# A change to a kernel

A Trainium2 kernel in Tile for eight cores. Each change is traced through the code before it is run; then its result is given, and at the end why.

## The inputs

From the reference program:

~~~python
kernel_name = 'mk_seq_postln_d1_jaxref_r4_3dbb13'
~~~

The reference program's inputs, by name, type and shape, before any split over the cores:

~~~text
L0_attn_u: bfloat16 [2, 2048, 256]
L0_attn_in_proj_w: bfloat16 [256, 1288]
L0_attn_conv_weight: bfloat16 [768, 1, 4]
L0_attn_conv_bias: bfloat16 [768]
L0_attn_dt_bias: bfloat16 [8]
L0_attn_A_log: bfloat16 [8]
L0_attn_D_param: bfloat16 [8]
L0_attn_norm_weight: bfloat16 [512]
L0_attn_out_proj_w: bfloat16 [512, 256]
L0_ffn_Wr: bfloat16 [256, 8]
L0_ffn_W1: bfloat16 [8, 256, 1024]
L0_ffn_b1: bfloat16 [8, 1024]
L0_ffn_W2: bfloat16 [8, 1024, 256]
L0_ffn_b2: bfloat16 [8, 256]
~~~

## The kernel

This version passes the check below. Parts that the changes do not touch are left out, as marked.

~~~python
import concourse.bass as bass
from concourse import mybir
from concourse.libnrt import PhysicalAddress, get_dma_mask_from_physical, logical_to_physical_core_id
from concourse.kernels.custom_comms.operand import DstId, remote_transfer
BF = mybir.dt.bfloat16
F32 = mybir.dt.float32
I16 = mybir.dt.int16
ACT = mybir.ActivationFunctionType
ALU = mybir.AluOpType
AX = mybir.AxisListType
NT = 4
H = 8
E = 8
CAP = 64
LIMIT = 64
NP = 4
EPS = 1e-5
def input_shard_spec():
    return {"L0_attn_u": ("core_a", ("core_b", "hbm"), None)}
def route(arm, dst_rank):
    base = arm.logical - arm.logical % 8
    pd = logical_to_physical_core_id(base + dst_rank, arm.node_id_4, trn_type="TRN2")
    pa = PhysicalAddress.from_phys(pd)
    return DstId(rid=pa.rid, pnc=pa.pnc), get_dma_mask_from_physical(arm.pa.phys, pd)
def pick(mask, taken, n):
    eng = [e for e in range(16) if (mask & ~taken) >> e & 1][:n]
    assert len(eng) == n
    return sum(1 << e for e in eng)
def kernel(tc, ins, outs):
# ... lines 30 to 34 left out
    V, S, G, T = nc.vector, nc.scalar, nc.gpsimd, nc.tensor
    def after(later, earlier, sync=False):
        cls = mybir.DependencyClass.Sync if sync else mybir.DependencyClass.NoSync
        tc.add_manual_dep(later.ins, earlier.ins.name, mybir.DependencyInfo(cls, mybir.DependencyReason.DATA), reason="order")
    from contextlib import ExitStack
    with ExitStack() as top:
        sb = top.enter_context(tc.sbuf_pool(name="sb", bufs=1))
        ps = top.enter_context(tc.psum_pool(name="ps", bufs=4))
        def pa(shape, dt, name):
            return ps.tile(shape, dt, name=name, tag="a", bufs=2)
        def ph_(shape, dt, name):
            return ps.tile(shape, dt, name=name, tag="h", bufs=2)
        def py_(shape, dt, name):
            return ps.tile(shape, dt, name=name, tag="y", bufs=2)
        def pc_(i, shape, dt, name):
            return ps.tile(shape, dt, name=name, tag=f"c{i}", bufs=1)
        turn = [0]
        def pn(shape, dt, name):
            i = turn[0] % 6
            turn[0] += 1
            return (ph_, py_, lambda *x: pc_(0, *x), ph_, py_, lambda *x: pc_(1, *x))[i](shape, dt, name)
        inbox = sb.tile([128, 3, 512], BF, name="inbox")
        tin = sb.tile([128, 2, 4], F32, name="tin")
        halo = sb.tile([3, 256], BF, name="halo")
        every = sb.tile([128, 8, 1024], BF, name="every")
        cc = top.enter_context(tc.collective(replica_groups=[list(range(8))],
                                             shared_outs=[inbox[:], tin[:], halo[:], every[:]], sems=6))
        ut = sb.tile([128, NT, 256], BF, name="ut")
        nc.sync.dma_start(out=ut[:], in_=u.rearrange("b (t p) d -> p (b t) d", p=128))
        w_in = sb.tile([128, 2, 1288], BF, name="w_in", tag="w_in")
        winr = win.rearrange("(k p) c -> p k c", p=128)
        nc.scalar.dma_start(out=w_in[:, :, 512:1288], in_=winr[:, :, 512:1288])
        dtb = sb.tile([128, H], BF, name="dtb")
        nc.sync.dma_start(out=dtb[:], in_=ins["L0_attn_dt_bias"][:].partition_broadcast(128))
        alog = sb.tile([128, H], BF, name="alog")
        nc.sync.dma_start(out=alog[:], in_=ins["L0_attn_A_log"][:].partition_broadcast(128))
        cw = sb.tile([128, 6, 4], BF, name="cw")
        nc.sync.dma_start(out=cw[:], in_=ins["L0_attn_conv_weight"].rearrange("(c p) o k -> p c (o k)", p=128))
        cb_bf = sb.tile([128, 6], BF, name="cb_bf")
        nc.sync.dma_start(out=cb_bf[:], in_=ins["L0_attn_conv_bias"].rearrange("(c p) -> p c", p=128),)
        wr = sb.tile([128, 2, E + 1], BF, name="wr")
# ... lines 76 to 78 left out
        dcol = sb.tile([128, 4], BF, name="dcol")
# ... lines 80 to 82 left out
        w_out = sb.tile([128, 4, 256], BF, name="w_out")
        nc.sync.dma_start(out=w_out[:], in_=wout.rearrange("(c p) d -> p c d", p=128))
        nw = sb.tile([128, 4], BF, name="nw")
        nc.sync.dma_start(out=nw[:], in_=ins["L0_attn_norm_weight"].rearrange("(c p) -> p c", p=128))
        b1r = sb.tile([64, 128], BF, name="b1r")
        nc.sync.dma_start(out=b1r[:], in_=ins["L0_ffn_b1"].rearrange("e (ft f) -> (e ft) f", f=128))
        b2 = sb.tile([E, 256], BF, name="b2")
        nc.sync.dma_start(out=b2[:], in_=ins["L0_ffn_b2"][:, :])
        w1 = sb.tile([128, E, 2, 1024], BF, name="w1")
        w2 = sb.tile([128, E, 8, 256], BF, name="w2")
        def load_w(i, behind=None):
            e = i // 2
            if i % 2 == 0:
                d = nc.sync.dma_start(out=w1[:, e], in_=W1d[e].rearrange("(k p) f -> p k f", p=128))
            else:
                d = nc.sync.dma_start(out=w2[:, e], in_=W2d[e].rearrange("(ft p) d -> p ft d", p=128))
            if behind is not None:
                after(d, behind, sync=True)
        for i in range(4):
            load_w(i)
        ones = sb.tile([128, 512], BF, name="ones")
        V.memset(ones[:], 1.0)
        zer = sb.tile([128, 512], BF, name="zer")
        V.memset(zer[:], 0.0)
        ident = sb.tile([128, 128], BF, name="ident")
        G.affine_select(out=ident[:], in_=ones[:, 0:128], pattern=[[-1, 128]], compare_op=ALU.is_equal, fill=0.0, base=0, channel_multiplier=1)
        le = sb.tile([128, 128], BF, name="le")
        G.affine_select(out=le[:], in_=ones[:, 0:128], pattern=[[1, 128]], compare_op=ALU.is_ge, fill=0.0, base=0, channel_multiplier=-1)
        gt = sb.tile([128, 128], BF, name="gt")
        G.affine_select(out=gt[:], in_=ones[:, 0:128], pattern=[[-1, 128]], compare_op=ALU.is_gt, fill=0.0, base=0, channel_multiplier=1)
        S.preload_act_table_set("natural_log_exp_and_others")
        pw = pa([128, 512], F32, "pw")
        for i in range(9):
            T.matmul(pw[:], lhsT=ones[:, 0:128], rhs=ones[:], start=True, stop=True)
        for arm in tc.SwitchCoreId([mybir.EngineType.Pool], n=512):
            r = arm.logical % 8
            q = r % 4
            dst, mask = route(arm, r - q + (q + 1) % 4)
            cc.remote_dma_fused([remote_transfer(dst_ids=[dst], dma_engine_mask=pick(mask, 0, 1), remote_sem=cc.sems[0].sem,
                                                 src=ut[125:128, NT - 1, :] if q < 3 else zer[0:3, 0:256], dst=halo[:])])
        cc.wait_inc(cc.sems[0], 1, acquire=[halo[:]])
        dgs = sb.tile([128, 3072], BF, name="dgs", tag="dgs")[:].rearrange("p (c i j) -> p c i j", c=6, i=4)
# ... lines 125 to 127 left out
        uT = sb.tile([128, 2, 515], BF, name="uT")
        for k in range(2):
            p = pa([128, 512], BF, "puT")
            for t in range(NT):
                T.transpose(p[:, t * 128:(t + 1) * 128], ut[:, t, k * 128:(k + 1) * 128], ident[:])
            if k == 0:
                V.tensor_copy(uT[:, k, 3:515], p[:])
            else:
                S.copy(uT[:, k, 3:515], p[:])
        xpre = sb.tile([128, 6, 515], BF, name="xpre", tag="xpre")
        xs = sb.tile([128, 6, 512], BF, name="xs")
        order = [4, 5, 0, 1, 2, 3]
        pdt = pa([128, NT, H], F32, "pdt")
        for t in range(NT):
            for k in range(2):
                T.matmul(pdt[:, t, :], lhsT=uT[:, k, 3 + t * 128:3 + (t + 1) * 128], rhs=w_in[:, k, 1280:1288], start=(k == 0), stop=(k == 1))
        sm = lambda nm: sb.tile([128, NT, H], F32, name=nm)
# ... lines 145 to 147 left out
        aexp = sb.tile([128, H], F32, name="aexp")
        S.activation(out=aexp[:], in_=alog[:], func=ACT.Exp)
        S.activation(out=eu[:], in_=nab[:], func=ACT.Exp)
        V.tensor_scalar(out=wv[:], in0=eu[:], scalar1=1.0, scalar2=None, op0=ALU.add)
        S.activation(out=lnw[:], in_=wv[:], func=ACT.Ln)
# ... lines 153 to 160 left out
        dAb = sb.tile([128, 2, NT, H], BF, name="dAb")
# ... lines 162 to 164 left out
        for i, ct in enumerate(order):
# ... lines 166 to 168 left out
            if i % 3 == 2:
                V.tensor_copy(xpre[:, ct, 3:515], p[:])
            else:
                S.copy(xpre[:, ct, 3:515], p[:])
        won = sb.tile([128, 4, 272], BF, name="won")
        woT = sb.tile([128, 2, 512], BF, name="woT", tag="woT")
        for k in range(2):
            p = pn([128, 512], BF, "pwo")
            for ct in range(4):
                T.transpose(p[:, ct * 128:(ct + 1) * 128], w_out[:, ct, k * 128:(k + 1) * 128], ident[:])
            S.copy(woT[:, k, :], p[:])
        ph = pa([128, 2, 4], BF, "ph")
        for k in range(2):
            T.transpose(ph[:, k, 0:3], halo[:, k * 128:(k + 1) * 128], ident[0:3, 0:3])
        V.tensor_copy(uT[:, :, 0:3], ph[:, :, 0:3])
        p3 = pa([128, 6, 4], F32, "p3")
        for ct2 in range(6):
            for k in range(2):
                p3_i = T.matmul(p3[:, ct2, 0:3], lhsT=w_in[:, k, 512 + ct2 * 128:512 + (ct2 + 1) * 128], rhs=uT[:, k, 0:3], start=(k == 0), stop=(k == 1))
        V.tensor_copy(xpre[:, :, 0:3], p3[:, :, 0:3])
        prv = pa([128, 3, NT, H], F32, "prv")
        for j, lhs in enumerate((ones[:, 0:128], gt[:], le[:])):
            for hl in range(2):
                a = T.matmul(prv[:, j].rearrange("p t h -> p (t h)"), lhsT=lhs, rhs=dAb[:, hl].rearrange("p t h -> p (t h)"), start=(hl == 0), stop=(hl == 1))
                after(a, p3_i)
        tt = sb.tile([128, 9, 4], F32, name="tt")
# ... lines 195 to 198 left out
        tmsg = sb.tile([128, 4], F32, name="tmsg")
# ... lines 200 to 202 left out
        nwf = sb.tile([128, 4], F32, name="nwf")
        late = V.tensor_copy(nwf[:], nw[:])
        after(late, dA_i)
        ww = sb.tile([128, 4, E], F32, name="ww")
        uwr = sb.tile([128, NT, E], F32, name="uwr")
        swr = sb.tile([128, E], F32, name="swr")
        def router_weights(behind):
            a = G.tensor_scalar(out=swr[:], in0=ww9[:, 4, 0:E], scalar1=-1.0 / 256, scalar2=None, op0=ALU.mult)
            after(a, behind)
            sw4 = swr[:].unsqueeze(1).to_broadcast([128, 4, E])
            G.tensor_tensor(out=ww[:], in0=ww9[:, 0:4, E:E + 1].to_broadcast([128, 4, E]), in1=sw4, op=ALU.mult)
            G.tensor_tensor(out=ww[:], in0=ww[:], in1=ww9[:, 0:4, 0:E], op=ALU.add)
            G.tensor_tensor(out=ww[:], in0=ww[:], in1=nwf[:].unsqueeze(2).to_broadcast([128, 4, E]), op=ALU.mult)
            G.tensor_copy(won[:, :, 256:264], ww[:])
            G.tensor_tensor(out=won[:, :, 264:272], in0=ww[:], in1=won[:, :, 256:264], op=ALU.subtract)
            G.tensor_tensor(out=uwr[:], in0=u9[:, :, E:E + 1].to_broadcast([128, NT, E]), in1=sw4, op=ALU.mult)
            G.tensor_tensor(out=uwr[:], in0=uwr[:], in1=u9[:, :, 0:E], op=ALU.add)
        mhalf = sb.tile([128, 4], F32, name="mhalf")
        V.memset(mhalf[:], -0.5)
        rank = sb.tile([128, E], F32, name="rank")
        G.iota(rank[:], pattern=[[-1, E]], base=E, channel_multiplier=0, allow_small_or_imprecise_dtypes=True)
        lt = sb.tile([128, 128], BF, name="lt")
        G.affine_select(out=lt[:], in_=ones[:, 0:128], pattern=[[1, 128]], compare_op=ALU.is_gt, fill=0.0, base=0, channel_multiplier=-1)
        iot = sb.tile([128, 512], I16, name="iot")
        G.iota(iot[:], pattern=[[1, 512]], base=0, channel_multiplier=0)
        sbase = sb.tile([128, E], BF, name="sbase")
        G.iota(sbase[:], pattern=[[1, E]], base=0, channel_multiplier=0, allow_small_or_imprecise_dtypes=True)
        late = V.tensor_scalar(out=sbase[:], in0=sbase[:], scalar1=CAP / 128.0, scalar2=None, op0=ALU.mult)
        after(late, dA_i)
        for arm in tc.SwitchCoreId([mybir.EngineType.Pool], n=512):
            r = arm.logical % 8
            q = r % 4
            trs, taken = [], 0
            for k in range(2):
# ... lines 237 to 239 left out
                trs.append(remote_transfer(dst_ids=[dst], dma_engine_mask=m, remote_sem=cc.sems[4].sem,
                                           src=tmsg[:] if q + k + 1 < 4 else zer[:, 0:8].bitcast(F32), dst=tin[:, k, :]))
            cc.remote_dma_fused(trs)
        cc.wait_inc(cc.sems[4], 2, acquire=[tin[:]])
        rev, ecs, wst = (sm(n) for n in ("rev", "ecs", "wst"))
        tde = sb.tile([128, 9, 4], F32, name="tde")
        S.activation(out=rev[:], in_=prv[:, 1], func=ACT.Exp)
# ... lines 247 to 250 left out
        cb = sb.tile([128, 6], F32, name="cb")
        late = V.tensor_copy(cb[:], cb_bf[:])
        after(late, wst_i)
        cwf = sb.tile([128, 4], F32, name="cwf")
        late = V.tensor_copy(cwf[:], cw[:, 3, :])
        after(late, dA_i)
        acc = sb.tile([128, 512], F32, name="acc", tag="M2")
# ... lines 258 to 262 left out
        for c in range(NT):
            Al = sb.tile([128, H, 128], BF, name="Al", tag=f"Al{c}")
# ... lines 265 to 269 left out
        econ = sb.tile([128, 16], F32, name="econ")
        V.memset(econ[:], 2.718281828459045)
        tix = sb.tile([128, 2, 4], F32, name="tix")
# ... lines 273 to 276 left out
        tie = sb.tile([128, 2, 4], F32, name="tie")
        G.tensor_tensor(out=tie[:].rearrange("p k c -> p (k c)"), in0=econ[:, 0:8], in1=tix[:].rearrange("p k c -> p (k c)"), op=ALU.pow)
        din = sb.tile([128, 8, 128], BF, name="din")
        G.affine_select(out=din[:], in_=tie[:].rearrange("p k c -> p (k c)").unsqueeze(2).to_broadcast([128, 8, 128]), pattern=[[0, 8], [-1, 128]],
                        compare_op=ALU.is_equal, fill=0.0, base=0, channel_multiplier=1)
        ddk = sb.tile([128, 6, 4, 128], BF, name="ddk", tag="ddk")
        xt = sb.tile([128, NT, 512], BF, name="xt", tag="xt")
        xdt = sb.tile([128, NT, 512], BF, name="xdt")
        xw = sb.tile([128, NT, 512], BF, name="xw", tag="xw")
        Bt = sb.tile([128, NT, 128], BF, name="Bt")
        SlT = sb.tile([128, 3, 4, 128], BF, name="SlT", tag="SlT")
        Sbf = sb.tile([128, NT, 512], BF, name="Sbf", tag="Sbf")
        msg = sb.tile([128, 4, 128], BF, name="msg")
        gz = sb.tile([128, NT, 512], BF, name="gz")
        with tc.manual_schedule(engines={mybir.EngineType.PE, mybir.EngineType.Activation, mybir.EngineType.DVE}):
            def silu(ct, src, cols=slice(0, 512)):
                a = S.activation(out=xs[:, ct, cols], in_=src, func=ACT.Silu, bias=cb[:, ct:ct + 1])
                after(a, last_exp)
            def conv(ct, cols=(0, 512)):
                p = pn([128, 512], F32, "pcv")
                lo, hi = cols
                for i in range(4):
                    T.matmul(p[:, 0:hi - lo], lhsT=dgs[:, ct, i, :], rhs=xpre[:, ct, lo + i:hi + i], start=(i == 0), stop=(i == 3))
                silu(ct, p[:, 0:hi - lo], slice(lo, hi))
            def diagonals(groups):
                for j in groups:
                    for ct in range(4):
                        V.tensor_scalar(out=ddk[:, j, ct, :], in0=ident[:], scalar1=tde[:, j + 1, ct:ct + 1], scalar2=None, op0=ALU.mult)
# ... lines 305 to 311 left out
            conv(2, (256, 512))
            pb = pa([128, NT, 128], BF, "pb")
            for c in range(NT):
                T.transpose(pb[:, c, :], xs[:, 4, c * 128:(c + 1) * 128], ident[:])
            V.tensor_copy(Bt[:], pb[:])
            pg = pa([128, NT, 128], F32, "pg")
            for c in range(NT):
                T.matmul(pg[:, c, :], lhsT=xs[:, 4, c * 128:(c + 1) * 128], rhs=xs[:, 5, c * 128:(c + 1) * 128], start=True, stop=True)
            Gm = sb.tile([128, NT, 128], BF, name="Gm")
# ... lines 321 to 323 left out
            def tokx(c):
                p = pxs[c] = pn([128, H, 64], BF, "pxT")
                for ct in range(4):
                    T.transpose(p[:, 2 * ct:2 * ct + 2, :].rearrange("p h q -> p (h q)"), xs[:, ct, c * 128:(c + 1) * 128], ident[:])
                last_xw[0] = V.tensor_tensor(out=xw[:, c].rearrange("p (h q) -> p h q", h=H), in0=p[:], in1=wst[:, c].unsqueeze(2).to_broadcast([128, H, 64]), op=ALU.mult)
            def plain(c, copy=S.copy):
                copy(xt[:, c], pxs[c][:].rearrange("p h q -> p (h q)"))
            def local(c):
                p = pn([128, 4, 128], F32, "pslT")
                for ct in range(4):
                    T.matmul(p[:, ct, :], lhsT=xw[:, c, ct * 128:(ct + 1) * 128], rhs=Bt[:, c, :], start=True, stop=True)
                S.copy(SlT[:, c], p[:])
            def zmul(c):
                p = pn([128, 512], F32, "pz")
                for k in range(2):
                    T.matmul(p[:], lhsT=uT[:, k, 3 + c * 128:3 + (c + 1) * 128], rhs=w_in[:, k, 0:512], start=(k == 0), stop=(k == 1))
                return p
# ... lines 341 to 343 left out
            local(0)
            pe = pa([128, 4, 128], F32, "pend")
            pel = {0: 5, 1: 4, 2: 2}
            fin = lambda c: [T.matmul(pe[:, ct, :], lhsT=ddk[:, pel[c], ct, :], rhs=SlT[:, c, ct, :], start=(c == 0 and ct == 0), stop=False, skip_group_check=True) for ct in range(4)]
            local(1)
            plain(1)
# ... lines 350 to 354 left out
            for ct in range(4):
                T.matmul(pe[:, ct, :], lhsT=ddk[:, pel[2], ct, :], rhs=SlT[:, 2, ct, :], start=False, stop=True, skip_group_check=True)
            S.copy(msg[:], pe[:])
            zs_ = [zmul(c) for c in range(2)]
            for c in range(NT):
                last_silu = S.activation(out=gz[:, c, :], in_=zs_[c][:], func=ACT.Silu)
                if c == 1:
                    pww = pa([128, 5, E + 1], F32, "pww")
                    for ct in range(4):
                        for k in range(2):
# ... lines 365 to 367 left out
                    ww9 = sb.tile([128, 5, E + 1], F32, name="ww9")
                    S.copy(ww9[:], pww[:])
                    pu = pa([128, NT, E + 1], F32, "pu")
                    for t in range(NT):
                        for k in range(2):
                            T.matmul(pu[:, t, :], lhsT=uT[:, k, 3 + t * 128:3 + (t + 1) * 128], rhs=wr[:, k, :], start=(k == 0), stop=(k == 1))
                    u9 = sb.tile([128, NT, E + 1], F32, name="u9")
                    S.copy(u9[:], pu[:])
                    b1T = sb.tile([128, 64], F32, name="b1T")
                    pb1 = pa([128, 64], BF, "pb1")
                    T.transpose(pb1[:], b1r[:], ident[0:64, 0:64])
                    S.copy(b1T[:], pb1[:])
                    zs_ += [zmul(2), zmul(3)]
            plain(2, V.tensor_copy)
            plain(3, V.tensor_copy)
            pSs = {}
            def home(c, behind=None):
                p = pSs[c] = pc_(c % 2, [128, 4, 128], F32, "pS")
                for ct in range(4 if c else 0):
                    T.matmul(p[:, ct, :], lhsT=Bt[:, c - 1, :], rhs=xw[:, c - 1, ct * 128:(ct + 1) * 128], start=(ct == 0), stop=False, skip_group_check=True)
                    for c2 in range(c - 1):
                        j = {(0, 2): 0, (1, 3): 1, (0, 3): 3}[(c2, c)]
                        T.matmul(p[:, ct, :], lhsT=SlT[:, c2, ct, :], rhs=ddk[:, j, ct, :], start=False, stop=False, skip_group_check=True)
            home(0)
            home(1)
        dn01 = sb.tile([128, 3072], BF, name="dn01", tag="dgs")[:].rearrange("p (q n) -> p q n", q=24)
        dn = [dn01[:, 0:12], dn01[:, 12:16], dn01[:, 16:20]]
        ecx = sb.tile([128, 3, 4], F32, name="ecx")
        merged = sb.tile([128, 512], BF, name="merged")
        part = sb.tile([128, 2, 512], BF, name="part")
        G.tensor_copy(ecx[:, 0], tde[:, 0])
        last_ecx = G.tensor_tensor(out=ecx[:, 1:3], in0=tie[:], in1=tde[:, 0].unsqueeze(1).to_broadcast([128, 2, 4]), op=ALU.mult)
        def far(i, j):
            for ct in range(4):
                V.tensor_scalar(out=dn[i][:, ct], in0=ident[:], scalar1=tde[:, j, ct:ct + 1], scalar2=None, op0=ALU.mult)
        with tc.manual_schedule(engines={mybir.EngineType.DVE}):
            for q in range(12):
                V.tensor_scalar(out=dn[0][:, q], in0=ident[:], scalar1=ecx[:, q // 4, q % 4:q % 4 + 1], scalar2=None, op0=ALU.mult)
# ... lines 406 to 411 left out
        ddg = sb.tile([128, 4, 128], BF, name="ddg")
        G.affine_select(out=ddg[:], in_=dcol[:].unsqueeze(2).to_broadcast([128, 4, 128]), pattern=[[0, 4], [-1, 128]],
                        compare_op=ALU.is_equal, fill=0.0, base=0, channel_multiplier=1)
        y0 = sb.tile([128, NT, 512], BF, name="y0", tag="y0")
# ... lines 416 to 419 left out
        def decay(c):
            L = Ls[c] = sb.tile([128, H, 128], BF, name="L", tag=f"L{c}")
            for g in range(2):
                p = ph_([128, 4, 128], F32, "pseg")
                for h4 in range(4):
                    T.matmul(p[:, h4, :], lhsT=Als[c][:, g * 4 + h4, :], rhs=le[:], start=True, stop=True)
                a = S.activation(out=L[:, g * 4:(g + 1) * 4, :], in_=p[:], func=ACT.Exp)
                after(a, last_silu)
                last_L[0] = a
        def masked(c, eng):
            M = Ms[c] = sb.tile([128, H, 128], BF, name="M", tag=f"M{c}")
            eng.tensor_tensor(out=M[:], in0=Ls[c][:], in1=Gm[:, c].unsqueeze(1).to_broadcast([128, H, 128]), op=ALU.mult)
        def xdts(c):
            return G.tensor_tensor(out=h8(xdt[:, c]), in0=h8(xt[:, c]), in1=hb(dt[:, c]), op=ALU.mult)
        def within(c, behind=None):
            cs = slice(c * 128, (c + 1) * 128)
            y = Ys[c] = py_([128, 512], F32, "Y")
            for ct in range(4):
                T.matmul(y[:, ct * 128:(ct + 1) * 128], lhsT=xs[:, ct, cs], rhs=ddg[:, ct, :], start=(ct == 0), stop=False, skip_group_check=True)
            for h in range(H):
                a = T.matmul(y[:, h * 64:(h + 1) * 64], lhsT=Ms[c][:, h, :], rhs=xdt[:, c, h * 64:(h + 1) * 64], start=False, stop=False, skip_group_check=True)
                if h == 0 and behind is not None:
                    after(a, behind)
        def merge():
            q4 = lambda ap: ap.rearrange("p (c n) -> p c n", c=4)
            for k in range(2):
                G.tensor_tensor(out=q4(part[:, k]), in0=q4(inbox[:, k + 1]), in1=tie[:, k].unsqueeze(2).to_broadcast([128, 4, 128]), op=ALU.mult)
            G.tensor_tensor(out=merged[:], in0=part[:, 0], in1=part[:, 1], op=ALU.add)
            G.tensor_tensor(out=merged[:], in0=merged[:], in1=inbox[:, 0], op=ALU.add)
        def arrive(c):
            p = pSs[c]
            for ct in range(4):
                cs = slice(ct * 128, (ct + 1) * 128)
                if c >= 2:
                    T.matmul(p[:, ct, :], lhsT=merged[:, cs], rhs=dn[c - 1][:, ct], start=False, stop=True, skip_group_check=True)
                for k in range(0 if c >= 2 else 3):
                    d = dn[0][:, 4 * k + ct, :] if c else (din[:, (k - 1) * 4 + ct, :] if k else ident[:])
                    T.matmul(p[:, ct, :], lhsT=inbox[:, k, cs], rhs=d, start=(c == 0 and ct == 0 and k == 0), stop=(k == 2), skip_group_check=True)
        def keep(c, copy):
            copy(Sbf[:, c], pSs[c][:].rearrange("p c n -> p (c n)"))
        def before(c):
            yos[c] = (pa if c < 2 else ph_)([128, 512], F32, "yo")
            T.matmul(yos[c][:], lhsT=xs[:, 5, c * 128:(c + 1) * 128], rhs=Sbf[:, c], start=True, stop=True)
        def scaled_before(c):
            V.tensor_tensor(out=h8(y0[:, c]), in0=h8(yos[c][:]), in1=hb(ecs[:, c]), op=ALU.mult)
        def close(c):
            T.matmul(Ys[c][:], lhsT=ident[:], rhs=y0[:, c], start=False, stop=True, skip_group_check=True)
        def gated(c):
            V.tensor_tensor(out=yg[:, c, 0:512], in0=Ys[c][:], in1=gz[:, c], op=ALU.mult)
        xdts(0)
        xdts(1)
        for arm in tc.SwitchCoreId([mybir.EngineType.Pool], n=512):
            r = arm.logical % 8
            q = r % 4
            trs, taken = [], 0
            for k in range(3):
# ... lines 476 to 478 left out
                trs.append(remote_transfer(dst_ids=[dst], dma_engine_mask=m, remote_sem=cc.sems[1].sem,
                                           src=msg[:].rearrange("p c n -> p (c n)") if q + k + 1 < 4 else zer[:], dst=inbox[:, k, :]))
            cc.remote_dma_fused(trs)
        cc.wait_inc(cc.sems[1], 15, acquire=[inbox[:]])
        xdts(2)
        last_xdt = xdts(3)
        mark = sb.tile([128, 8], BF, name="mark")
# ... lines 486 to 489 left out
        yg = sb.tile([128, 6, 515], BF, name="yg", tag="xpre")
        def idle(n):
            p = pa([128, 512], F32, "pw")
            for i in range(n):
                T.matmul(p[:], lhsT=ones[:, 0:128], rhs=ones[:], start=True, stop=True)
        with tc.manual_schedule(engines={mybir.EngineType.PE, mybir.EngineType.Activation, mybir.EngineType.DVE}):
            decay(0)
            arrive(0)
            keep(0, V.tensor_copy)
            decay(1)
            arrive(1)
            keep(1, S.copy)
            before(0)
            masked(0, V)
# ... lines 504 to 515 left out
        ygT = sb.tile([128, 2, 1288], BF, name="ygT", tag="w_in")[:].rearrange("p a b -> p (a b)")[:, 0:2048].rearrange("p (t c n) -> p t c n", t=NT, c=4)
        x1 = sb.tile([128, NT, 256], F32, name="x1", tag="xt")
        x1h = sb.tile([128, NT, 256], BF, name="x1h", tag="woT")
        f1 = lambda nm, *d: sb.tile([128, *d], F32, name=nm)
        ss, rinv, nmr, nm2, mx, zs, pmax, sx, slot = (f1(n, NT) for n in ("ss", "rinv", "nmr", "nm2", "mx", "zs", "pmax", "sx", "slot"))
        mv = f1("mv", NT, 2)
        lg, df, ex, sc, tmp = (f1(n, NT, E) for n in ("lg", "df", "ex", "sc", "tmp"))
        oh = sb.tile([128, NT, E], BF, name="oh")
        sqj, sqv = (sb.tile([128, 512], BF, name=n) for n in ("sqj", "sqv"))
        P = [sb.tile([128, 2, 512], BF, name="P", tag=f"Al{i}") for i in range(2)]
        PT = [sb.tile([128, NP, 256], BF, name="PT", tag=f"M{i}") for i in range(2)]
        xe = sb.tile([128, 3072], BF, name="xe", tag="dgs")[:, 0:2048].rearrange("p (k e a s) -> p k e a s", k=2, e=E, a=2)
        last_po = [None]
        def busy(n, behind):
            p = ph_([128, 512], F32, "pw")
            for i in range(n):
                a = T.matmul(p[:], lhsT=ones[:, 0:128], rhs=ones[:], start=True, stop=True)
                after(a, behind, sync=(i == 0))
                after(a, last_po[0])
        def chain(hf):
# ... lines 536 to 539 left out
            for c in (2 * hf, 2 * hf + 1):
                pt = (pa if hf else ph_)([128, 4, 128], BF, "ptT")
                for ct in range(4):
                    T.transpose(pt[:, ct, :], yg[:, c, ct * 128:(ct + 1) * 128], ident[:])
                a = S.copy(ygT[:, c], pt[:])
                if c % 2 == 0:
                    S.activation(out=sqj[:], in_=yg[:, c, 0:512], func=ACT.Square, accum_out=ss[:, c:c + 1])
                else:
                    V.scalar_tensor_tensor(out=sqv[:], in0=yg[:, c, 0:512], scalar=1.0, in1=yg[:, c, 0:512], op0=ALU.mult, op1=ALU.mult, accum_out=ss[:, c:c + 1])
            V.tensor_scalar(out=rinv[:, hs], in0=ss[:, hs], scalar1=1.0 / 512, scalar2=EPS, op0=ALU.mult, op1=ALU.add)
# ... lines 550 to 554 left out
            for c in (2 * hf, 2 * hf + 1):
                po = pa([128, 272], F32, "po")
                pos.append(po)
                for ct in range(4):
                    T.matmul(po[:, 0:264], lhsT=ygT[:, c, ct], rhs=won[:, ct, 0:264], start=(ct == 0), stop=False, skip_group_check=True)
                    last_po[0] = T.matmul(po[:, 256:264], lhsT=ygT[:, c, ct], rhs=won[:, ct, 264:272], start=False, stop=(ct == 3), skip_group_check=True)
            if hf == 0:
                decay(3)
                b = S.preload_act_table_set("gelu_and_others")
                if b is not None:
                    after(b, last_L[0])
            def projected(c):
                po = pos[c % 2]
                r = sb.tile([128, 256], F32, name="r", tag=f"r{c}")
                rs.append(r)
                V.scalar_tensor_tensor(out=lg[:, c, :], in0=po[:, 256:264], scalar=rinv[:, c:c + 1], in1=uwr[:, c, :], op0=ALU.mult, op1=ALU.add)
                return V.scalar_tensor_tensor(out=r[:], in0=po[:, 0:256], scalar=rinv[:, c:c + 1], in1=ut[:, c, :], op0=ALU.mult, op1=ALU.add)
            def stats(c):
                st = sb.tile([128, 6], F32, name="st", tag=f"st{c}")
                V.bn_stats(out=st[:], in_=rs[c % 2][:])
                return st
            c0, c1 = 2 * hf, 2 * hf + 1
            projected(c0)
            st0 = stats(c0)
            projected(c1)
            V.tensor_reduce(out=mx[:, hs], in_=lg[:, hs], axis=AX.X, op=ALU.max)
            V.bn_aggr(out=mv[:, c0, :], in_=st0[:])
            for c in (c0, c1):
                V.scalar_tensor_tensor(out=sc[:, c], in0=lg[:, c], scalar=mx[:, c:c + 1], in1=rank[:], op0=ALU.is_equal, op1=ALU.mult)
            st1 = stats(c1)
            V.tensor_reduce(out=sx[:, hs], in_=sc[:, hs], axis=AX.X, op=ALU.max)
            V.bn_aggr(out=mv[:, c1, :], in_=st1[:])
            a = V.tensor_tensor(out=oh[:, hs], in0=sc[:, hs], in1=B3(sx[:, hs]), op=ALU.is_equal)
            V.tensor_scalar(out=mv[:, hs, 1], in0=mv[:, hs, 1], scalar1=EPS, scalar2=None, op0=ALU.add)
            V.tensor_scalar(out=nmr[:, hs], in0=mv[:, hs, 0], scalar1=-1.0, scalar2=None, op0=ALU.mult)
            G.tensor_tensor(out=mv[:, hs, 1], in0=mv[:, hs, 1], in1=mhalf[:, 0:2], op=ALU.pow)
            G.tensor_tensor(out=nmr[:, hs], in0=nmr[:, hs], in1=mv[:, hs, 1], op=ALU.mult)
            if hf == 0:
                home(2)
                arrive(2)
                keep(2, S.copy)
                within(2)
            yield
            ppos = pa([128, 2, E], F32, "ppos")
            T.matmul(ppos[:, 0, :], lhsT=ones[:, 0:128], rhs=sbase[:], start=True, stop=False, skip_group_check=True)
            T.matmul(ppos[:, 1, :], lhsT=ones[:, 0:128], rhs=sbase[:], start=False, stop=False, skip_group_check=True)
            T.matmul(ppos[:, 0, :], lhsT=lt[:], rhs=oh[:, 2 * hf, :], start=False, stop=False, skip_group_check=True)
            T.matmul(ppos[:, 1, :], lhsT=ones[:, 0:128], rhs=oh[:, 2 * hf, :], start=False, stop=False, skip_group_check=True)
            b = T.matmul(ppos[:, 1, :], lhsT=lt[:], rhs=oh[:, 2 * hf + 1, :], start=False, stop=True, skip_group_check=True)
            if hf == 0:
                home(3)
                arrive(3)
                before(2)
            V.tensor_tensor(out=tmp[:, hs], in0=ppos[:], in1=oh[:, hs], op=ALU.mult)
            V.tensor_reduce(out=slot[:, hs], in_=tmp[:, hs], axis=AX.X, op=ALU.add)
            for j in range(2):
                t = 2 * hf + j
                V.tensor_scalar(out=P[hf][:, j, :], in0=iot[:], scalar1=slot[:, t:t + 1], scalar2=None, op0=ALU.is_equal)
            S.activation(out=x1h[:, c0, :], in_=rs[0][:], func=ACT.Identity, scale=mv[:, c0, 1:2], bias=nmr[:, c0:c0 + 1])
            V.tensor_scalar(out=x1h[:, c1, :], in0=rs[1][:], scalar1=mv[:, c1, 1:2], scalar2=nmr[:, c1:c1 + 1], op0=ALU.mult, op1=ALU.add)
            if hf == 0:
                masked(3, V)
            for j in range(2):
                c = 2 * hf + j
                G.tensor_scalar(out=x1[:, c, :], in0=rs[j][:], scalar1=mv[:, c, 1:2], scalar2=nmr[:, c:c + 1], op0=ALU.mult, op1=ALU.add)
            yield
        def prob(hf):
            hs = slice(2 * hf, 2 * hf + 2)
            V.tensor_tensor(out=df[:, hs], in0=lg[:, hs], in1=mx[:, hs].unsqueeze(2).to_broadcast([128, 2, E]), op=ALU.subtract)
            V.tensor_tensor(out=df[:, hs], in0=df[:, hs], in1=mv[:, hs, 1].unsqueeze(2).to_broadcast([128, 2, E]), op=ALU.mult)
            a = S.activation(out=ex[:, hs], in_=df[:, hs], func=ACT.Tanh, scale=0.5)
            after(a, last_L[0])
            V.tensor_scalar(out=sc[:, hs], in0=ex[:, hs], scalar1=-1.0, scalar2=1.0, op0=ALU.mult, op1=ALU.add)
            V.reciprocal(out=sc[:, hs], in_=sc[:, hs])
            V.scalar_tensor_tensor(out=ex[:, hs], in0=ex[:, hs], scalar=1.0, in1=sc[:, hs], op0=ALU.add, op1=ALU.mult)
            V.tensor_reduce(out=zs[:, hs], in_=ex[:, hs], axis=AX.X, op=ALU.add)
            V.reciprocal(out=pmax[:, hs], in_=zs[:, hs])
        def gather(hf):
            for k in range(2):
                p = pa([128, 512], F32, "pgx")
                for j in range(2):
                    a = T.matmul(p[:], lhsT=x1h[:, 2 * hf + j, k * 128:(k + 1) * 128], rhs=P[hf][:, j, :], start=(j == 0), stop=(j == 1))
                (V.tensor_copy if k == 0 and hf == 1 else S.copy)(xe[:, k, :, hf, :], p[:].rearrange("p (e s) -> p e s", e=E))
            return a
        ohT = [sb.tile([E, 2, 128], BF, name="ohT", tag=f"ohT{i}") for i in range(2)]
        def turned(hf):
            p = (ph_ if hf else lambda *x: pc_(1, *x))([E, 2, 128], BF, "poh")
            for j in range(2):
                T.transpose(p[:, j, :], oh[:, 2 * hf + j, :], ident[:])
            S.copy(ohT[hf][:], p[:])
            for j in range(2):
                p = pa([128, NP, 128], BF, "pPT")
                for i in range(NP):
                    T.transpose(p[:, i, :], P[hf][:, j, i * 128:(i + 1) * 128], ident[:])
                V.tensor_copy(PT[hf][:, :, j * 128:(j + 1) * 128], p[:])
        pcs = [None, None]
        most = sb.tile([128, 2], F32, name="most")
        many = sb.tile([128, 1], mybir.dt.int32, name="many")
        def crowd():
            p = pa([128, 2, E], F32, "pcrowd")
            for hf in range(2):
                for j in range(2):
                    T.matmul(p[:, hf], lhsT=ones[:, 0:128], rhs=oh[:, 2 * hf + j, :], start=(j == 0), stop=(j == 1))
            V.tensor_reduce(out=most[:, 0:1], in_=p[:].rearrange("p a e -> p (a e)"), axis=AX.X, op=ALU.max)
            V.tensor_scalar(out=many[:], in0=most[:, 0:1], scalar1=float(LIMIT), scalar2=None, op0=ALU.is_gt)
        def loaded():
            return nc.values_load(many[0:1, 0:1], min_val=0, max_val=1, skip_runtime_bounds_check_because="it is the result of a comparison")
        def dense():
            xT = sb.tile([128, 6, 4, 128], BF, name="xT", tag="ddk")[:].rearrange("p a b c -> p (a b c)")[:, 0:1024].rearrange("p (k n) -> p k n", k=2)
            hd = sb.tile([128, 6, 515], BF, name="hd", tag="xpre")[:].rearrange("p a b -> p (a b)")[:, 0:2048].rearrange("p (f n) -> p f n", f=4)
            wgt = sb.tile([128, E, NT], F32, name="wgt")
            V.tensor_tensor(out=wgt[:].rearrange("p e t -> p t e"), in0=oh[:], in1=pmax[:].unsqueeze(2).to_broadcast([128, NT, E]), op=ALU.mult)
            for k in range(2):
                p = pa([128, 512], BF, "pxe")
                for t in range(NT):
                    T.transpose(p[:, t * 128:(t + 1) * 128], x1h[:, t, k * 128:(k + 1) * 128], ident[:])
                S.copy(xT[:, k, :], p[:])
            b1h = b1T[:].rearrange("p (e f) -> p e f", e=E)
            with tc.For_i(0, E, 1) as i:
                for h in range(2):
                    for f in range(4):
                        p = pa([128, 512], F32, "pud")
                        ft = 4 * h + f
                        for k in range(2):
                            T.matmul(p[:], lhsT=w1[:, bass.ds(i, 1), k, ft * 128:(ft + 1) * 128].rearrange("p o j -> p (o j)"), rhs=xT[:, k, :], start=(k == 0), stop=(k == 1))
                        S.activation(out=hd[:, f, :], in_=p[:], func=ACT.Gelu, bias=b1h[:, bass.ds(i, 1), ft])
                    for hf in range(2):
                        p = py_([128, 2, 256], F32, "pdd")
                        for j in range(2):
                            t = 2 * hf + j
                            for f in range(4):
                                T.matmul(p[:, j, :], lhsT=hd[:, f, t * 128:(t + 1) * 128], rhs=w2[:, bass.ds(i, 1), 4 * h + f, :].rearrange("p o d -> p (o d)"), start=(f == 0), stop=(f == 3))
                        for j in range(2):
                            t = 2 * hf + j
                            V.scalar_tensor_tensor(out=x1[:, t, :], in0=p[:, j, :], scalar=wgt[:, bass.ds(i, 1), t], in1=x1[:, t, :], op0=ALU.mult, op1=ALU.add)
            for hf in range(2):
                p = py_([128, 2, 256], F32, "pdb")
                for j in range(2):
                    T.matmul(p[:, j, :], lhsT=ohT[hf][:, j, :], rhs=b2[:], start=True, stop=True)
                for j in range(2):
                    t = 2 * hf + j
                    V.scalar_tensor_tensor(out=x1[:, t, :], in0=p[:, j, :], scalar=pmax[:, t:t + 1], in1=x1[:, t, :], op0=ALU.mult, op1=ALU.add)
            V.tensor_scalar(out=pmax[:], in0=pmax[:], scalar1=0.0, scalar2=None, op0=ALU.mult)
        steps = [(e, (hf,)) for hf in range(2) for e in range(E)]
        hTs, yts, yes = {}, {}, {}
        units = [0]
        def unit(e, hfs, fts, on_pe):
            u = units[0]
            units[0] += 1
            nf, w = len(fts), CAP * len(hfs)
            f0 = e * 8 + fts[0]
            p = (pa if u > 4 and u % 2 == 0 else ph_)([128, nf, w], F32, "ph")
            if on_pe:
                T.matmul(p[:], lhsT=b1r[:], rhs=ident[0:64, f0:f0 + nf].unsqueeze(2).to_broadcast([64, nf, w]), start=True, stop=False, skip_group_check=True)
            for i, ft in enumerate(fts):
                for k in range(2):
                    rhs = xe[:, k, e].rearrange("p a s -> p (a s)") if len(hfs) == 2 else xe[:, k, e, hfs[0], :]
                    T.matmul(p[:, i, :], lhsT=w1[:, e, k, ft * 128:(ft + 1) * 128], rhs=rhs, start=(not on_pe and k == 0), stop=(k == 1 and (i == nf - 1 or not on_pe)), skip_group_check=True)
            src = p
            if not on_pe:
                src = sb.tile([128, nf, w], F32, name="hb", tag=f"L{2 + u % 2}")
                V.tensor_tensor(out=src[:], in0=p[:], in1=b1T[:, f0:f0 + nf].unsqueeze(2).to_broadcast([128, nf, w]), op=ALU.add)
            hT = sb.tile([128, nf, w], BF, name="hT", tag=f"hT{u % 4}")
            a = S.activation(out=hT[:], in_=src[:], func=ACT.Gelu)
            after(a, last_L[0])
            return [hT[:, i, :] for i in range(nf)]
        def up(n):
            e, hfs = steps[n]
            on_pe = n < 4 or n == len(steps) - 1
            if len(hfs) == 1:
                hTs[n] = unit(e, hfs, range(8), on_pe)
            else:
                hTs[n] = unit(e, hfs, range(4), on_pe) + unit(e, hfs, range(4, 8), on_pe)
        def down(n):
            e, hfs = steps[n]
            na, i, j = len(hfs), n // 2, n % 2
            if j == 0:
                yts[i] = py_([128, 512], F32, "pyt")
            y2 = yts[i][:, 0:256 * na].rearrange("p (k e s) -> p k e s", k=2, e=2)
            for k in range(2):
                for ft in range(8):
                    T.matmul(y2[:, k, j, :], lhsT=w2[:, e, ft, k * 128:(k + 1) * 128], rhs=hTs[n][ft], start=(ft == 0), stop=(ft == 7), skip_group_check=True)
            if j == 1:
                yT = yes[i] = sb.tile([128, 1024], BF, name="yT", tag=f"L{i % 2}")[:, 0:256 * na].rearrange("p (k a e s) -> p k a e s", k=2, a=na, e=2)
                if na == 1:
                    (V.tensor_copy if hfs[0] else S.copy)(yT[:, :, 0], y2)
                else:
                    for k in range(2):
                        V.tensor_copy(yT[:, k].rearrange("p a e s -> p e a s"), y2[:, k].rearrange("p e (a s) -> p e a s", a=2))
        def flip(i):
            hfs = steps[2 * i][1]
            na = len(hfs)
            tr = yts[i][:, 256:384].bitcast(BF) if na == 1 else py_([128, 512], BF, "ptr")[:]
            for a in range(na):
                for k in range(2):
                    T.transpose(tr[:, (2 * a + k) * 128:(2 * a + k + 1) * 128], yes[i][:, k, a].rearrange("p e s -> p (e s)"), ident[:])
            ye = sb.tile([128, 1024], BF, name="ye", tag=f"M{2 + i % 2}")
            S.copy(ye[:, 0:256 * na], tr)
            yes[i] = {hf: ye[:, 256 * a:256 * (a + 1)] for a, hf in enumerate(hfs)}
        def combine(i):
            e, hfs = steps[2 * i]
            for hf in hfs:
                first, last = i % NP == 0, i % NP == NP - 1
                if first:
                    pcs[hf] = pc_(hf, [128, 2, 256], F32, "pc")
                    for j in range(2):
                        T.matmul(pcs[hf][:, j, :], lhsT=ohT[hf][:, j, :], rhs=b2[:], start=(j == 0), stop=False, skip_group_check=True)
                for j in range(2):
                    T.matmul(pcs[hf][:, j, :], lhsT=PT[hf][:, e // 2, j * 128:(j + 1) * 128], rhs=yes[i][hf], start=False, stop=last, skip_group_check=True)
        ot = every[:, 0].rearrange("p (t d) -> p t d", t=NT)
        mv2 = sb.tile([128, NT, 2], F32, name="mv2")
        def final(ts):
            vs = {}
            def total(t):
                v = vs[t] = sb.tile([128, 256], F32, name="v", tag=f"r{t}")
                V.scalar_tensor_tensor(out=v[:], in0=pcs[t // 2][:, t % 2, :], scalar=pmax[:, t:t + 1], in1=x1[:, t, :], op0=ALU.mult, op1=ALU.add)
            def stats(t):
                st = vs[t, 0] = sb.tile([128, 6], F32, name="st2", tag=f"st{t}")
                V.bn_stats(out=st[:], in_=vs[t][:])
            def spread(t):
                V.bn_aggr(out=mv2[:, t, :], in_=vs[t, 0][:])
                V.tensor_scalar(out=mv2[:, t, 1:2], in0=mv2[:, t, 1:2], scalar1=EPS, scalar2=None, op0=ALU.add)
                G.tensor_tensor(out=mv2[:, t, 1:2], in0=mv2[:, t, 1:2], in1=mhalf[:, 0:1], op=ALU.pow)
            def scaled(t):
                V.tensor_scalar(out=ot[:, t, :], in0=vs[t][:], scalar1=mv2[:, t, 0:1], scalar2=mv2[:, t, 1:2], op0=ALU.subtract, op1=ALU.mult)
            t, t2 = ts
            with tc.manual_schedule(engines={mybir.EngineType.DVE}):
                total(t)
                stats(t)
                spread(t)
                total(t2)
                stats(t2)
                scaled(t)
                spread(t2)
                scaled(t2)
        o = out[:, :, :].rearrange("b (q t p) d -> p (b q) t d", p=128, t=NT)
        ev = every[:].rearrange("p r (t d) -> p r t d", t=NT)
        def collect(ts, sem, engs):
            n = len(ts)
            cols = slice(ts[0] * 256, (ts[0] + n) * 256)
            for arm in tc.SwitchCoreId(engs, n=512):
                r = arm.logical % 8
                dst, mask = route(arm, 0)
                if r > 0:
                    cc.remote_dma_fused([remote_transfer(dst_ids=[dst], dma_engine_mask=mask, remote_sem=cc.sems[sem].sem,
                                                         src=ot[:, ts[0]:ts[0] + n, :].rearrange("p t d -> p (t d)"), dst=every[:, r, cols])])
                else:
                    k = 0
                    for r2 in range(1, 8):
                        ps2 = logical_to_physical_core_id(arm.logical + r2, arm.node_id_4, trn_type="TRN2")
                        k += bin(get_dma_mask_from_physical(ps2, arm.pa.phys)).count("1")
                    cc.wait_inc(cc.sems[sem], k, acquire=[every[:, 1:8, cols]])
                    for t in ts:
                        nc.sync.dma_start(out=o[:, :, t], in_=ev[:, :, t])
        with tc.manual_schedule(engines={mybir.EngineType.PE, mybir.EngineType.DVE}):
            for _ in chain(0):
                pass
            scaled_before(2)
            gather(0)
            keep(3, S.copy)
            before(3)
            close(2)
            gated(2)
            scaled_before(3)
            within(3)
            up(0)
            close(3)
            gated(3)
            second = chain(1)
            next(second)
            up(1)
            turned(0)
            down(0)
            next(second)
            up(2)
            down(1)
            up(3)
            flip(0)
            down(2)
            next(second)
            combine(0)
            down(3)
            gather(1)
            flip(1)
            prob(0)
            combine(1)
            crowd()
        ns = len(steps)
        for n in range(4, ns + 2):
            if n < ns:
                up(n)
            if n >= 7 and n % 2 == 1:
                flip((n - 3) // 2)
            if 5 <= n <= ns:
                down(n - 1)
            if n >= 7 and n % 2 == 1:
                combine((n - 3) // 2)
            if n == 6:
                turned(1)
                prob(1)
            if n == 7:
                full = loaded()
            if n == 9:
                with tc.If(full > 0):
                    dense()
                final((0, 1))
            if n == 11:
                collect((0, 1), 2, [mybir.EngineType.Pool, mybir.EngineType.SP])
        final((2, 3))
        collect((2,), 3, [mybir.EngineType.Pool, mybir.EngineType.SP])
        collect((3,), 5, [mybir.EngineType.Pool, mybir.EngineType.SP])
~~~

## The check

Each version is built for the chip and then run in the instruction-level simulator with its race detector on. The run must end, and the outputs must be finite and agree with the reference within bounds. A version can fail by a data race, a semaphore race, a deadlock, NaN or inf, wrong values, a read of memory that it has not written, or a refusal by the build. The simulator fills memory that was never written with NaN and refuses most reads of bytes that still belong to an earlier tile. Tile gives a tile its slot at its first write; tiles of one tag take their slots in the order in which the code first writes them, while other ready work may be reordered; a deadlock over slots is found when the kernel is built. The race detector takes semaphore waits and drains, with what follows from them, as order. Queue order serves between TensorE's matmuls and transposes, except in the row-tile case below; on another engine it does not order a compute instruction's write after an earlier compute instruction's read, whatever the distance. It also counts as data races, when nothing orders them, two engines on one PSUM bank and 32-partition quadrant, reads included; two matmuls from different row tiles of one tiling mode into one bank and quadrant; and two Pool instructions in which different Q7 cores both read or both write the same 16 partitions, the cores being counted from each operand's start partition. A wait on an engine's compute instruction covers its earlier compute instructions. Most reads of SBUF or PSUM bytes last written under another tensor's name are refused, padding included.

## Change 1, to the kernel above

~~~diff
--- before.py
+++ after.py
@@ -664,22 +664,24 @@
             hd = sb.tile([128, 6, 515], BF, name="hd", tag="xpre")[:].rearrange("p a b -> p (a b)")[:, 0:2048].rearrange("p (f n) -> p f n", f=4)
             wgt = sb.tile([128, E, NT], F32, name="wgt")
             V.tensor_tensor(out=wgt[:].rearrange("p e t -> p t e"), in0=oh[:], in1=pmax[:].unsqueeze(2).to_broadcast([128, NT, E]), op=ALU.mult)
+            pu = pa([128, 512], F32, "pud")
+            pd = py_([128, 2, 256], F32, "pdd")
             for k in range(2):
-                p = pa([128, 512], BF, "pxe")
+                p = pu[:, 0:256].bitcast(BF)
                 for t in range(NT):
                     T.transpose(p[:, t * 128:(t + 1) * 128], x1h[:, t, k * 128:(k + 1) * 128], ident[:])
-                S.copy(xT[:, k, :], p[:])
+                S.copy(xT[:, k, :], p)
             b1h = b1T[:].rearrange("p (e f) -> p e f", e=E)
             with tc.For_i(0, E, 1) as i:
                 for h in range(2):
                     for f in range(4):
-                        p = pa([128, 512], F32, "pud")
+                        p = pu
                         ft = 4 * h + f
                         for k in range(2):
                             T.matmul(p[:], lhsT=w1[:, bass.ds(i, 1), k, ft * 128:(ft + 1) * 128].rearrange("p o j -> p (o j)"), rhs=xT[:, k, :], start=(k == 0), stop=(k == 1))
                         S.activation(out=hd[:, f, :], in_=p[:], func=ACT.Gelu, bias=b1h[:, bass.ds(i, 1), ft])
                     for hf in range(2):
-                        p = py_([128, 2, 256], F32, "pdd")
+                        p = pd
                         for j in range(2):
                             t = 2 * hf + j
                             for f in range(4):
@@ -688,7 +690,7 @@
                             t = 2 * hf + j
                             V.scalar_tensor_tensor(out=x1[:, t, :], in0=p[:, j, :], scalar=wgt[:, bass.ds(i, 1), t], in1=x1[:, t, :], op0=ALU.mult, op1=ALU.add)
             for hf in range(2):
-                p = py_([128, 2, 256], F32, "pdb")
+                p = pd
                 for j in range(2):
                     T.matmul(p[:, j, :], lhsT=ohT[hf][:, j, :], rhs=b2[:], start=True, stop=True)
                 for j in range(2):
@@ -778,7 +780,7 @@
             def scaled(t):
                 V.tensor_scalar(out=ot[:, t, :], in0=vs[t][:], scalar1=mv2[:, t, 0:1], scalar2=mv2[:, t, 1:2], op0=ALU.subtract, op1=ALU.mult)
             t, t2 = ts
-            with tc.manual_schedule(engines={mybir.EngineType.DVE}):
+            def whole():
                 total(t)
                 stats(t)
                 spread(t)
@@ -787,6 +789,11 @@
                 scaled(t)
                 spread(t2)
                 scaled(t2)
+            if t == 0:
+                whole()
+            else:
+                with tc.manual_schedule(engines={mybir.EngineType.DVE}):
+                    whole()
         o = out[:, :, :].rearrange("b (q t p) d -> p (b q) t d", p=128, t=NT)
         ev = every[:].rearrange("p r (t d) -> p r t d", t=NT)
         def collect(ts, sem, engs):
@@ -840,26 +847,37 @@
             combine(1)
             crowd()
         ns = len(steps)
-        for n in range(4, ns + 2):
+        def step(n):
             if n < ns:
                 up(n)
-            if n >= 7 and n % 2 == 1:
-                flip((n - 3) // 2)
-            if 5 <= n <= ns:
-                down(n - 1)
-            if n >= 7 and n % 2 == 1:
-                combine((n - 3) // 2)
+            if n >= 8 and n % 2 == 0:
+                flip((n - 4) // 2)
+            if 6 <= n <= ns + 1:
+                down(n - 2)
+            if n >= 8 and n % 2 == 0:
+                combine((n - 4) // 2)
             if n == 6:
                 turned(1)
                 prob(1)
-            if n == 7:
-                full = loaded()
-            if n == 9:
-                with tc.If(full > 0):
-                    dense()
-                final((0, 1))
-            if n == 11:
-                collect((0, 1), 2, [mybir.EngineType.Pool, mybir.EngineType.SP])
+        every3 = {mybir.EngineType.PE, mybir.EngineType.DVE, mybir.EngineType.Activation}
+        with tc.manual_schedule(engines=every3):
+            for n in range(4, 9):
+                step(n)
+        full = loaded()
+        with tc.manual_schedule(engines=every3):
+            for n in range(9, 11):
+                step(n)
+        with tc.If(full > 0):
+            dense()
+        with tc.manual_schedule(engines=every3):
+            step(11)
+            final((0, 1))
+            for n in range(12, 14):
+                step(n)
+        collect((0, 1), 2, [mybir.EngineType.Pool, mybir.EngineType.SP])
+        with tc.manual_schedule(engines=every3):
+            for n in range(14, ns + 3):
+                step(n)
         final((2, 3))
         collect((2,), 3, [mybir.EngineType.Pool, mybir.EngineType.SP])
         collect((3,), 5, [mybir.EngineType.Pool, mybir.EngineType.SP])
~~~

### Trace

1. Hunks in order.
   - `dense` head: hoists `pu = pa(...)` (tag a) and `pd = py_(...)` (tag y). The `pxe` transposes now land in `pu[:, 0:256].bitcast(BF)`.
   - `dense` loop: `pud` becomes `pu`, `pdd` becomes `pd`. No tile is named inside the loop.
   - `dense` tail: `pdb` becomes `pd`.
   - `final`: the body becomes `whole()`. Only ts=(2, 3) opens its own manual DVE schedule.
   - Main loop: `step(n)` runs `down(n - 2)`, with `flip` and `combine` on even n. Manual order covers PE, DVE and Activation; `loaded()`, `If`, `final((0, 1))` and `collect((0, 1))` move.

2. Coverage of indices, with ns = 16. `up(n)` runs for n=4..15. `down(n - 2)` under `6 <= n <= ns + 1` gives 4..15 for n=6..17. `flip((n - 4) // 2)` for n=8,10,..,18 gives 2..7, and `combine` the same. The ranges 4..8, 9..10, 11, 12..13, 14..18 leave no gap. Steps 0..3 and flips 0 and 1 remain in the earlier block. All work is present once.

3. Data order of one pair. `down(4)` at n=6 writes `yts[2]`, `down(5)` at n=7 fills j=1 and copies to `yes[2]`, and `flip(2)` at n=8 reads it. The last pair: `down(14)` at 16, `down(15)` at 17, `flip(7)` and `combine(7)` at 18. Producer precedes consumer everywhere.

4. Does the longer lag overrun `tag=f"hT{u % 4}"`? Each `up` uses one unit, so u = n. `up(8)` reuses hT0 of `up(4)`, read by `down(4)` at n=6. Generally `up(n)` needs `down(n - 4)`, run at step n-2. `up(5)`, `up(6)` and `up(7)` need downs 1, 2 and 3, all in the earlier block. At most three are live, so manual PE order cannot stick here.

5. Does tag y (two banks) stick? At n=8, `flip(2)` uses `yts[2][:, 256:384]`, then `down(6)` opens `yts[3]` in the other bank. At n=10, `flip(3)` precedes `down(8)`, which opens `yts[4]`. At n=18 only `yts[7]` is live. `yts[i + 1]` always needs the bank of `yts[i - 1]`, flipped and copied a step pair earlier. The last reader, `S.copy(ye[:, 0:256 * na], tr)`, is earlier in Activation's order too. It closes.

6. Does flip collide with the results in the same bank? y2 occupies columns 0:256, and the transposes go to 256:384 only after `yes[i]` was copied out of y2, which is the data dependence. The transposes clear written bits, but no accumulation is open in that bank.

7. The SBUF tags in serial order. `hb` on L2/L3 is read by the Gelu in the same `up`. `yT` on L0/L1 is read by `flip(i)`, before `down` writes `yT` i+2: `yT` 2 at n=7, flipped at 8; `yT` 4 at n=11. `ye` on M2/M3 is read by `combine(i)`, before `flip(i + 2)`. No writer meets a live tile.

8. Tags a and h. `up` for even u above 4 takes tag a, else h, and its one reader (DVE add, or Gelu for n=15) follows at once. `turned(1)` at n=6 takes one h tile and two a tiles, each copied out immediately. Program order across the three engines is itself a feasible execution, so fixing it makes no cycle. `collect` and the Pool `pow` do not wait on later work of these engines.

9. Accumulators. `combine(0..3)` fills `pcs[0]` on c0; the last is at n=10, before `dense()` and `final((0, 1))`. `combine(4)` at n=12 opens `pcs[1]` on c1, whose former tile `poh` was copied by `turned(0)`. `PT[1]` and `ohT[1]` come from `turned(1)` at n=6. Both halves are ready before use.

10. Is anything missing when `dense()` runs? `pmax` for both halves needs `prob(0)` (earlier block) and `prob(1)` (n=6). `x1`, `x1h`, `oh`, `ohT` and `b1T` precede as well. `dense` ends with `pmax` scaled by 0. `final((0, 1))` and `final((2, 3))` both follow it, so `pcs * 0 + x1` holds on the taken path. `step(11)` in between touches neither `pmax` nor `x1`.

11. `full = loaded()` after step 8: `many` was written by `crowd()` in the earlier block. The value is used by the `If` only, after step 10. It closes.

12. Slots at the `If`. Live in y is `yts[4]` (j=0 half only); `yts[3]` was freed by `flip(3)` at n=10, so `pd` has a bank. The next y tile is `yts[5]` at n=12, after `pd`. In tag a, `up(10)`'s tile is read by the DVE add, so `pu` has a bank. One `pd` serves all, so only one y slot is demanded.

13. Is the bitcast legal? `pu[:, 0:256]` is 1024 bytes of F32, giving 512 BF columns; four transposes of 128 fill them with unit step and even runs. The PSUM page of the Trainium skill has each element landing at its own address in that form. `S.copy(xT[:, k, :], p)` reads BF from PSUM, which is allowed on ScalarE. The k=1 transposes rewrite what k=0's copy reads; Tile records that write after read on the one tile.

14. Stale bits under `pu`? Each loop group starts with `start=(k == 0)` over 512 columns, so it overwrites. For `pd`, j=1's start clears the bank's bits after j=0's group has ended; data stays. The tail's `start=True` pairs are the same case.

15. Reuse of single `pu` and `pd`. In the loop, f+1's matmul follows f's Gelu on `pu`, and hf=1's matmuls follow hf=0's DVE reads of `pd`; Tile orders these same-bank accesses of two engines. Over the back edge the default loop barrier drains all engines. `pd` is first written inside the loop and read after it. Its slot's earlier owner was freed outside, and no other y tile is first written in the loop. `hd` is likewise first written in the loop; unlike `pd`, it has no use after it. The printed lines show no cycle, though this is the least certain spot.

16. `final((0, 1))` inside `every3`: DVE order is total, stats, aggr, add, then total(t2), stats(t2), and `scaled(t)`, which waits on Pool's `pow`. That waits only on the earlier DVE add. No nested schedule is opened because t == 0. `v` on r0/r1 replaces tiles read by chain(0), long done.

17. `collect((0, 1))` after step 13 reads `ot[:, 0:2]`, written by `scaled`. Sems 2, 3 and 5 and their counts are unchanged. `final((2, 3))` writes other columns. Parts of `chain` are left out; they precede all moved code.

18. Weighing: index coverage, slots, banks and data order all close. The riskiest new access is `pd`, first written inside `For_i` and used after it; the loop barrier and the sole y-slot demand close it. The forecast is a pass, with a residual risk of a build-time slot problem there.

Verdict before the run: it passes the check (chance of passing: 76 in 100).

### Result

The version passed the check.

## Why change 1 passed

A near version deadlocked:

~~~text
concourse.bass_interp.DeadlockException: Deadlock detected!
Tile pdd_3054 (needed by I-3009, BassTileConditionalBlock from kernel.py::868) is waiting for a slot of tag 'y' of pool 'ps' (bufs=2); only 1 of that tag's slots is held (by pyt_2989), but this control-flow block can't start until as many are free as its body uses.
If the tiles on a line above must be live at the same time, raise bufs= for their tag or give some of them another tag.
Core 0, ins I-3167, InstTensorScalarPtr from kernel.py::770 deadlocked waiting for instruction I-3124, InstTensorScalarPtr from kernel.py::697 to complete in instruction I-3167
[cut]
~~~

From that version to this one:

~~~diff
--- before.py
+++ after.py
@@ -665,14 +665,16 @@
             wgt = sb.tile([128, E, NT], F32, name="wgt")
             V.tensor_tensor(out=wgt[:].rearrange("p e t -> p t e"), in0=oh[:], in1=pmax[:].unsqueeze(2).to_broadcast([128, NT, E]), op=ALU.mult)
+            pu = pa([128, 512], F32, "pud")
+            pd = py_([128, 2, 256], F32, "pdd")
             for k in range(2):
-                p = pa([128, 512], BF, "pxe")
+                p = pu[:, 0:256].bitcast(BF)
                 for t in range(NT):
                     T.transpose(p[:, t * 128:(t + 1) * 128], x1h[:, t, k * 128:(k + 1) * 128], ident[:])
-                S.copy(xT[:, k, :], p[:])
+                S.copy(xT[:, k, :], p)
             b1h = b1T[:].rearrange("p (e f) -> p e f", e=E)
             with tc.For_i(0, E, 1) as i:
                 for h in range(2):
                     for f in range(4):
-                        p = pa([128, 512], F32, "pud")
+                        p = pu
                         ft = 4 * h + f
                         for k in range(2):
@@ -680,5 +682,5 @@
                         S.activation(out=hd[:, f, :], in_=p[:], func=ACT.Gelu, bias=b1h[:, bass.ds(i, 1), ft])
                     for hf in range(2):
-                        p = py_([128, 2, 256], F32, "pdd")
+                        p = pd
                         for j in range(2):
                             t = 2 * hf + j
@@ -689,5 +691,5 @@
                             V.scalar_tensor_tensor(out=x1[:, t, :], in0=p[:, j, :], scalar=wgt[:, bass.ds(i, 1), t], in1=x1[:, t, :], op0=ALU.mult, op1=ALU.add)
             for hf in range(2):
-                p = py_([128, 2, 256], F32, "pdb")
+                p = pd
                 for j in range(2):
                     T.matmul(p[:, j, :], lhsT=ohT[hf][:, j, :], rhs=b2[:], start=True, stop=True)
~~~

The easiest place to break is the slot demand of tag `y` where the `If` holding `dense()` starts. At that point `down(8)`, run in step 10, has opened `yts[4]` and its second half comes only in step 11, so one of the two `y` banks is held across the block.

The message states the rule: a control-flow block "can't start until as many are free as its body uses". In the near version the body named `pdd` inside the loop and `pdb` after it, both through `py_`. Its message reports that only 1 of the tag's slots is held (by `pyt_2989`), yet the block holding `pdd_3054` could not start. With `bufs=2`, one held and one free, the body must have counted as wanting two. The holder could be released only by work that the manual order puts behind `final((0, 1))`, which waits for `dense()`, so the wait could not end.

The line `pd = py_([128, 2, 256], F32, "pdd")`, with `p = pd` at both uses, makes the body want a single `y` slot, which is free. `pu` does the same for tag `a`, where the body formerly named `pxe` and `pud`; the message names only tag `y`.

Sharing one bank stays sound, since each group restarts with `start=` and Tile orders the matmuls against the DVE reads.

On a chip. No chip run of this version is shown, and a pass in the simulator leaves that open.

The trace in hindsight. Step 12 decided it: `yts[4]` holds one `y` bank at the `If`, and "One `pd` serves all, so only one y slot is demanded". The near version's message bears out the first half, and the pass with the single `pd` bears out the second.

Step 15 says of `hd` that "it has no use after it"; apart from `pd`, the tail indeed uses only `ohT`, `b2`, `pmax` and `x1`, so that stands.

Step 8's "program order across the three engines is itself a feasible execution" does not cover the block's up-front demand for slots; the near version had such an order and still deadlocked, and step 12 is what covers it.

The pass settles the doubt in step 15 about `pd` first written inside `For_i` and read after it.

To carry over. When an `If` or loop is placed between manually ordered blocks, count per tag the slots its body uses, beyond those its tiles already hold, against the slots free at that point, since the block waits for all of them before it starts.
